# A change to a kernel

A Trainium2 kernel in raw Bass. Each change is traced through the code before it is run; then its result is given, and at the end why.

## The inputs

From the reference program:

~~~python
kernel_name = 'mk_xattn_ffn_d1_seqx_r4_17b2b6'
~~~

The reference program's inputs, by name, type and shape:

~~~text
x: float32 [1, 2048, 256]
ctx_1024: float32 [1, 1601, 256]
L0_xattn_w1: float32 [256, 1024]
L0_xattn_b1: float32 [1024]
L0_xattn_w2: float32 [1024, 256]
L0_xattn_b2: float32 [256]
L0_xattn_g1: float32 [256]
L0_xattn_beta1: float32 [256]
L0_xattn_g2: float32 [256]
L0_xattn_beta2: float32 [256]
L0_xattn_g3: float32 [256]
L0_xattn_beta3: float32 [256]
L0_ffn_wg: float32 [8, 256]
L0_ffn_w1: float32 [8, 512, 256]
L0_ffn_w3: float32 [8, 512, 256]
L0_ffn_w2: float32 [8, 256, 512]
~~~

## The kernel

This version passes the check below. Parts that the changes do not touch are left out, as marked.

~~~python
import numpy as np
import concourse.bass as bass
from concourse import mybir
from contextlib import ExitStack
F32, F16, U32, I32 = mybir.dt.float32, mybir.dt.float16, mybir.dt.uint32, mybir.dt.int32
ALU = mybir.AluOpType
ACT = mybir.ActivationFunctionType
X = mybir.AxisListType.X
P = 128
S, D = 2048, 256
L = 1601
DFF = 1024
NE, NI = 8, 512
# ... lines 14 to 21 left out
TB = 4
NB = NT // TB
# ... lines 24 to 32 left out
NP = KD * 2 + KI * D // CH
NJ = (TOP * S + NE * (P - 1)) // P
BL = NT
LISTS = (NE - 1) * BL + NJ
PW = 832
PARTS = ((0, 0), (0, 1), (1, 0))
def xattn_ffn_moe(nc, x, z, zT, w1, w2, wgT, we, b1, rows, out):
    with ExitStack() as ctx:
# ... lines 41 to 129 left out
        def inside(buf, at, shape, dt=F32):
            n = int(np.prod(shape[1:]))
            v = buf[:].rearrange("p a b -> p (a b)")[:, at:at + n].bitcast(dt)
# ... lines 133 to 151 left out
        names = """vec_in b1_in x_in0 x_in1 x_in2 x_in3 consts fill_made stage_in0 stage_in1 st_hi st_lo
# ... lines 153 to 159 left out
            m_stat m_agg m_var m_rstd m_h m_hhi m_hlo h_tr h_cp r_logit r_lg r_rk r_used r_dl r_exp r_cho r_rank r_slot r_rec
# ... lines 161 to 196 left out
        def wait(eng, name, n):
            eng.wait_ge(sm[name], n)
        def split_load(sp, piece, g, q):
# ... lines 200 to 204 left out
        def split_lo(dve, piece, g, q):
# ... lines 206 to 212 left out
                return
            if isinstance(s, int) and s == 0:
                fn(eng, expert_piece(0), N_SELF, 0)
                return
            fn(eng, expert_piece(s), 2 * s + (N_SELF - 1), 1)
            fn(eng, expert_piece(s + (second - 1)), 2 * s + N_SELF, 0)
        G_FF = N_SELF + LAST + NT
        per = -(-len(rest) // NB)
        def split_ff(fn, eng, j, some=None):
            for m, n in enumerate(rest[j * per:(j + 1) * per]):
                g = G_FF + j * per + m
                if some is None or m in some:
                    fn(eng, expert_piece(n), g, g % 2)
        def bridge_dve():
            nc.vector.memset(bridge[:, 0:1], 0.0)
        def bridge_pool(col):
            nc.gpsimd.tensor_tensor(bridge[:, col:col + 1], expo[:, 0:1], expo[:, 0:1], ALU.mult)
        def chunk_of(i):
            return -(-(i + 1) // 4)
        EARLY = 4
        S_CH = [0]
        for i in range(NT):
            S_CH.append(S_CH[-1] + chunk_of(i))
        C_CH = -(-L // CH)
        CW = [CH] * (C_CH - 1) + [L - CH * (C_CH - 1)]
        L0_STATS = {0: 2, 2: 3}
        L0_NORM = {1: 2, 3: 3}
# ... lines 240 to 246 stand in the diff
        def store_x1(sp, j):
            wait(sp, "n_x1", j + 1)
            sp.dma_start(out[j * TB * P:(j + 1) * TB * P, :].rearrange("(m p) d -> p m d", p=P),
                         y[:, j * TB:(j + 1) * TB, :]).then_inc(sm["x1_out"], 16)
        def store_h(sp, j):
            wait(sp, "m_hlo", j + 1)
            sp.dma_start(hrow[j * TB * P:(j + 1) * TB * P, :].rearrange("(m p) c -> p m c", p=P),
                         hs.rearrange("p m a d -> p m (a d)")).then_inc(sm["h_out"], 16)
        @block.sync
        def _(sp):
            def load_x(b, name):
                sp.dma_start(xin[:, b % 2], x[b * TB * P:(b + 1) * TB * P, :].rearrange("(m p) d -> p m d", p=P)
                             ).then_inc(sm[name + str(b % 2)], 16)
            for b in range(NB):
                sp.dma_start(y[:, b * TB:(b + 1) * TB, :],
                             x[b * TB * P:(b + 1) * TB * P, :].rearrange("(m p) d -> p m d", p=P)
                             ).then_inc(sm[f"x_in{b}"], 16)
            split_load(sp, pieces[0], 0, 0)
            split_load(sp, pieces[1], 1, 1)
            sp.dma_start(vec[:].rearrange("p a d -> p (a d)"), rows[:5 * D].partition_broadcast(P)).then_inc(sm["vec_in"], 16)
            sp.dma_start(b1c[:], b1).then_inc(sm["b1_in"], 16)
            wait(sp, "fill_made", 3)
            sp.dma_start(lists.rearrange("(p r) c -> p (r c)", p=P), fill.rearrange("p r c -> p (r c)")
                         ).then_inc(sm["fill_out"], 16)
            sp.dma_start(hrow[S:S + P, :], zero).then_inc(sm["fill_out"], 16)
            sp.dma_start(out[S:S + P, :], zero.bitcast(F32)).then_inc(sm["fill_out"], 16)
            for g in range(2, N_SELF):
                split_load(sp, pieces[g], g, g % 2)
            split_cross(split_load, sp, 0)
            split_cross(split_load, sp, 1)
# ... lines 277 to 279 left out
            for b in range(2):
                load_x(b, "x2_in")
            with sp.Fori(LOOP[0], LOOP[1] - 1, 2) as i:
                split_cross(split_load, sp, i)
                split_cross(split_load, sp, i + 1)
            for s in range(LOOP[1], NT):
                split_cross(split_load, sp, s)
            def load_rec(n, q):
                at = sp.value_load(tab[0:1, 1, bass.ds(n, 1)], min_val=0, max_val=LISTS - 1)
                sp.dma_start(rec[:, n, :], lists[bass.ds(at * P, P), :]).then_inc(sm[f"rec_in{q}"], 16)
            def load_recs(phase):
                blocks, n0, n1 = PHASES[phase]
                wait(sp, "r_tab", phase + 1)
                wait(sp, "rec_out", 16 * TOP * TB * blocks)
                looped = (n1 - n0) // 4 * 4 if n1 - n0 > 8 else 0
                if looped:
                    with sp.Fori(n0, n0 + looped - 3, 4) as n:
                        for q in range(4):
                            slot_ = (n0 + q) % 4
                            sp.wait_ge(sm[f"rec_in{slot_}"], 4 * n + 4 * (q - slot_))
                            load_rec(n + q, slot_)
                for n in range(n0 + looped, n1):
                    if n >= 4:
                        wait(sp, f"rec_in{n % 4}", 16 * (n // 4))
                    load_rec(n, n % 4)
            for j in range(NB):
                if j:
# ... lines 307 to 314 stand in the diff
            load_recs(1)
            load_recs(2)
            wait(sp, "e_add", 16 * NJ)
        @block.gpsimd
        def _(pool):
            g = nc.gpsimd
            inc = lambda r: r.then_inc(sm["consts"], 1)
            inc(g.memset(ident[:], 0.0))
            inc(g.memset(ident16[:], 0.0))
            inc(g.memset(mask[:], 0.0))
            inc(g.memset(expo[:], -0.5))
            inc(g.memset(ones[:], 1.0))
            inc(g.memset(tri[:], 1.0))
            wait(pool, "consts", 6)
            for t in (ident, ident16):
                inc(g.affine_select(out=t[:], in_=t[:], compare_op=ALU.not_equal, fill=1.0, base=0,
                                    pattern=[[-1, P]], channel_multiplier=1))
            inc(g.affine_select(out=mask[:], in_=mask[:], compare_op=ALU.is_ge, fill=MASKED, base=0,
                                pattern=[[-1, P]], channel_multiplier=1))
            def l0_rstd(b):
                wait(pool, "l0_var", b + 1)
                g.tensor_tensor(rstd4[:], veps4[:], expo[:], ALU.pow).then_inc(sm["l0_rstd"], 1)
            def l0_vlo(b):
                wait(pool, "l0_vhi", b + 1)
                g.tensor_tensor(yv[:, 1, b * TB:(b + 1) * TB, :], y[:, b * TB:(b + 1) * TB, :],
                                yv[:, 0, b * TB:(b + 1) * TB, :], ALU.subtract).then_inc(sm["l0_vlo"], 1)
            l0_rstd(0)
# ... lines 342 to 400 left out
            for i in range(LOOP[1], NT):
                c_step(i, i % 2)
            wait(pool, "c_y", NT)
            def bc(row, n=TB):
                return vec[:, row, :].unsqueeze(1).broadcast_to([P, n, D])
            def blk(j):
                return y[:, j * TB:(j + 1) * TB, :]
            def x_beta(j):
                wait(pool, f"x2_in{j % 2}", 16 * (j // 2 + 1))
                g.tensor_tensor(xin[:, j % 2], xin[:, j % 2], bc(1), ALU.add).then_inc(sm["f_xb"], 1)
            def y_b2(j):
                wait(pool, "f_ytr", j + 1)
                g.tensor_tensor(blk(j), blk(j), bc(4), ALU.add).then_inc(sm["n_yb"], 1)
            def rstd_of(pre, j):
                wait(pool, pre + "var", j + 1)
                g.tensor_tensor(rstd4[:], veps4[:], expo[:], ALU.pow).then_inc(sm[pre + "rstd"], 1)
            def scatter(j, ms):
                wait(pool, "r_slot", j + 1)
                wait(pool, "r_rec", TOP * (j + 1))
                for m in ms:
                    for c in range(TOP):
                        t = j * TB + m
                        g.indirect_dma_start(lists, bass.IndirectOffsetOnAxis(slots[:, c, t:t + 1], 0),
                                             recs[:, t, c, :], None).then_inc(sm["rec_out"], 16)
            wait(pool, "fill_out", 48)
            wait(pool, "vec_in", 32)
            x_beta(0)
# ... lines 428 to 437 stand in the diff
                    y_b2(j + 1)
                    rstd_of("n_", j)
            def phase_of(n):
                return [p for p, (_, n0, n1) in enumerate(PHASES) if n0 <= n < n1][0]
            def rows_of(p):
                return PHASES[p][0] * TB * P if p < 2 else S + P
            def gather(n):
                if n >= 2:
                    wait(pool, "e_xtr", n - 1)
                p = phase_of(n)
                wait(pool, "h_out", 16 * PHASES[p][0])
                wait(pool, f"rec_in{n % 4}", 16 * (n // 4 + 1))
                g.indirect_dma_start(xg[:, n % 2, :], None, hrow[:rows_of(p), :],
                                     bass.IndirectOffsetOnAxis(rec[:, n, 0:1], 0)).then_inc(sm[f"e_x{n % 2}"], 16)
            def add(n):
                p = phase_of(n)
                wait(pool, "x1_out", 16 * PHASES[p][0])
                wait(pool, "e_y", n + 1)
                if n:
                    wait(pool, "e_add", 16 * n)
                g.indirect_dma_start(out[:rows_of(p), :], bass.IndirectOffsetOnAxis(rec[:, n, 0:1], 0),
                                     ys[:, n % 2, :], None, compute_op=ALU.add).then_inc(sm["e_add"], 16)
            def recs_loaded(p):
                for q in range(4):
                    wait(pool, f"rec_in{q}", 16 * ((PHASES[p][2] - q + 3) // 4))
# ... lines 463 to 483 stand in the diff
            a = nc.scalar
            def copy(o, i):
                return a.activation(o, i, ACT.Copy)
            def l0_his(b):
                for k in range(KD):
                    wait(act_, "l0_tr", KD * b + k + 1)
                    copy(yT[:, 0, k, b * TB:(b + 1) * TB, :],
                         ps[2 + k][:].rearrange("p (m t) -> p m t", m=TB)).then_inc(sm["l0_hi"], 1)
                copy(yv[:, 0, b * TB:(b + 1) * TB, :], y[:, b * TB:(b + 1) * TB, :]).then_inc(sm["l0_vhi"], 1)
            def exps(pre, q, count, c, w):
                act_.wait_ge(sm[pre + "bias"], count)
                a.activation(prob[:, q, c * CH:c * CH + w], ps[c][:, :w], ACT.Exp, bias=nbias[:, q, :], scale=SM,
                             accum_out=esum[:, q, c:c + 1]).then_inc(sm[pre + "exp"], 1)
            def q_hi(t, q, k):
                act_.wait_ge(sm["c_qtr"], t + 1)
                copy(qT[:, q, 0, :, :], psT[k][:, P:P + D].rearrange("p (k t) -> p k t", k=KD)).then_inc(sm["c_qhi"], 1)
            def c_exps(t, q, c):
                exps("c_", q, t + 1, c, CW[c])
            grp = [0]
            def s_his(i, g):
                n = min(4, i + 1 - 4 * g)
                grp[0] += 1
                wait(act_, "s_tr", grp[0])
                copy(probT[:, i % 2, 0, 4 * g:4 * g + n, :],
                     psT[(grp[0] - 1) % 2][:, :n * P].rearrange("p (k t) -> p k t", k=n)).then_inc(sm["s_hi"], 1)
            def s_exps(i, c):
                exps("s_", i % 2, i + 1, c, min(CH, (i + 1) * P - c * CH))
# ... lines 511 to 570 left out
                a.activation(hid[:, f % 4, :], ps[f % 2][:], ACT.Relu, bias=b1c[:, f:f + 1],
                             scale=1.0 / WS).then_inc(sm["f_hi"], 1)
            def h_hi(j):
                wait(act_, "m_h", TB * (j + 1))
                if j:
                    wait(act_, "h_out", 16 * j)
                copy(hs[:, :, 0, :], h4).then_inc(sm["m_hhi"], 1)
            def h_copy(j):
                wait(act_, "h_tr", j + 1)
                for n in range(2):
                    copy(hT[:, 2 * n:2 * n + 2].rearrange("p m a k c -> p (m a k c)"),
                         ps[2 + n][:].bitcast(F16)).then_inc(sm["h_cp"], 1)
            def gates(j):
                wait(act_, "r_dl", j + 1)
                a.activation(ex[:], dl[:], ACT.Exp).then_inc(sm["r_exp"], 1)
            wait(act_, "b1_in", 16)
            y_hi(0)
            i = NT - 1
            c_his(i, i % 2, 0)
            c_his(i, i % 2, 1)
            relu(0, 0)
            relu(0, 1)
            c_his(i, i % 2, 2)
            c_his(i, i % 2, 3)
            relu(0, 2)
            relu(0, 3)
            split_cross(split_hi, act_, i)
# ... lines 598 to 613 stand in the diff
            def silu(n, q):
                act_.wait_ge(sm["e_up"], n + 1)
                a.activation(sil[:, q, :], ps[2 * q][:], ACT.Silu, scale=1.0 / WS).then_inc(sm["e_sil"], 1)
            def act_hi(n, q):
                act_.wait_ge(sm["e_tr"], n + 1)
                copy(actT[:, q, 0, :, :].rearrange("p k t -> p (k t)"), psT[q][:]).then_inc(sm["e_ahi"], 1)
            def e_step(n, q, nxt=True):
                silu(n, q)
                act_hi(n - 1, 1 - q)
                if nxt:
                    x_copy(n + 1, 1 - q)
            x_copy(0, 0)
            silu(0, 0)
# ... lines 627 to 632 stand in the diff
                x_copy(n + 1, 1 - n % 2)
                if n == H_AT - 1:
                    h_hi(NB - 1)
                if n == LOGITS_AT:
                    gates(NB - 1)
            with act_.Fori(E_LOOP, NJ - 2, 2) as n:
                e_step(n, 0)
                e_step(n + 1, 1)
            e_step(NJ - 1, 0, False)
            act_hi(NJ - 1, 0)
        @block.tensor
        def _(pe):
            t = nc.tensor
            def mm3(o, lhs, rhs, first, last):
                for n, (a, b) in enumerate(PARTS):
                    r = t.matmul(o, lhs(a), rhs(b), start=first and n == 0, stop=last and n == 2)
                return r
            def l0_trans(b):
                wait(pe, "l0_nrm", TB * (b + 1))
                if b:
                    wait(pe, "l0_lo", KD * b)
                for k in range(KD):
                    for m in range(TB):
                        r = t.transpose(ps[2 + k][:, m * P:(m + 1) * P], y[:, b * TB + m, k * P:(k + 1) * P], ident[:])
                    r.then_inc(sm["l0_tr"], 1)
            wait(pe, "consts", 9)
            l0_trans(0)
# ... lines 660 to 778 left out
                    c_scores(i + 1, 1 - q, (0, 1))
                c_trans(i, q, 2)
                if nxt:
                    c_scores(i + 1, 1 - q, (2, 3))
                c_pv(i, q, 0)
                c_trans(i, q, 3)
                if nxt2:
                    q_trans(i + 2, q, 1)
                c_pv(i, q, 1)
                c_pv(i, q, 2)
                c_pv(i, q, 3)
            for i in range(LOOP[0]):
                c_step(i, i % 2)
            with pe.Fori(LOOP[0], LOOP[1] - 1, 2) as i:
                c_step(i, 0)
                c_step(i + 1, 1)
            for i in range(LOOP[1], NT - 1):
                c_step(i, i % 2, i + 1 < NT, i + 2 < NT)
            def y_trans(j):
                wait(pe, "c_y", TB * (j + 1))
                wait(pe, "c_lo", 4 * (NT if j else NT - 1))
                if j:
                    wait(pe, "f_ylo", KD * j)
                for k in range(KD):
                    for m in range(TB):
                        r = t.transpose(psT[k][:, m * P:(m + 1) * P], y[:, j * TB + m, k * P:(k + 1) * P], ident[:])
                r.then_inc(sm["f_ytr"], 1)
# ... lines 806 to 811 stand in the diff
                        r = mm3(ps[f % 2][:], lambda a: w1s[:, a, k, f * P:(f + 1) * P], lambda b: ybT[:, b, k, :],
                                k == 0, k == KD - 1)
                    r.then_inc(sm["f_up"], 1)
            def down(j, m):
                if m == 0:
                    wait(pe, "f_lo", KF * (j + 1))
                n = j * TB + m
                if n >= 2:
                    wait(pe, "n_u", n - 1)
                for f in range(KF):
                    r = mm3(psO[m % 2][:, :D], lambda a: hidT[:, a, f, m * P:(m + 1) * P], lambda b: w2s[:, b, f, :],
                            f == 0, f == KF - 1)
                r.then_inc(sm["f_down"], 1)
            def h_trans(j):
                wait(pe, "m_hlo", j + 1)
                if j:
                    wait(pe, "r_rk", j)
                    wait(pe, "r_used", max(0, j - (NB - 3))) if j > NB - 3 else None
                for m in range(TB):
                    for a in range(2):
                        for k in range(KD):
                            c = ((m % 2) * 2 * KD + a * KD + k) * P
                            r = t.transpose(ps[2 + m // 2][:].bitcast(F16)[:, c:c + P],
                                            hs[:, m, a, k * P:(k + 1) * P], ident16[:])
                r.then_inc(sm["h_tr"], 1)
            def logits(j):
                wait(pe, "h_cp", 2 * (j + 1))
                for m in range(TB):
                    for k in range(KD):
                        r = mm3(ps[2][:, m * NE:(m + 1) * NE], lambda a: hT[:, m, a, k, :], lambda b: wgs[:, b, k, :],
                                k == 0, k == KD - 1)
                r.then_inc(sm["r_logit"], 1)
            def ranks(j):
                wait(pe, "consts", 19)
                wait(pe, "r_cho", j + 1)
                for m in range(TB):
                    n = j * TB + m
                    o = ps[3][:, m * NE:(m + 1) * NE]
                    r = t.matmul(o, tri[:], cho[:, n, :], start=True, stop=n == 0)
                    for b in range(n):
                        r = t.matmul(o, ones[:], cho[:, b, :], start=False, stop=b == n - 1)
                r.then_inc(sm["r_rank"], 1)
            def counts(p):
                tiles = PHASES[p][0] * TB
                for n in range(tiles):
                    r = t.matmul(ps[2][:, CH - NE:], ones[:], cho[:, n, :], start=n == 0, stop=n == tiles - 1)
                r.then_inc(sm["r_count"], 1)
            y_trans(0)
            i = NT - 1
            c_trans(i, i % 2, 0)
            c_trans(i, i % 2, 1)
            wait(pe, "st_lo", N_SELF)
            ups(0, (0, 1))
            c_trans(i, i % 2, 2)
            c_pv(i, i % 2, 0)
            c_trans(i, i % 2, 3)
            ups(0, (2, 3))
            for g in (1, 2, 3):
                c_pv(i, i % 2, g)
            for j in range(NB):
                ups(j, range(0 if j else EARLY, KF))
                if not j:
                    wait(pe, "c_u", NT)
# ... lines 875 to 890 stand in the diff
                if not (isinstance(n, int) and n < 4):
                    pe.wait_ge(sm["e_y"], n - 3)
                for b in range(2 * KD):
                    r = t.transpose(psO[q][:, D:].bitcast(F16)[:, b * P:(b + 1) * P], xg[:, q, b * P:(b + 1) * P],
                                    ident16[:])
                r.then_inc(sm["e_xtr"], 1)
            def e_ups(n, q):
                at = pe.value_load(tab[0:1, 0, bass.ds(n, 1)], min_val=0, max_val=(NE - 1) * NP)
                pe.wait_ge(sm["e_xcp"], n + 1)
                if not (isinstance(n, int) and n < 2):
                    pe.wait_ge(sm["e_act"], n - 1)
                for h in range(2):
                    for k in range(KD):
                        r = mm3(ps[2 * q + h][:], lambda a: xT[:, q, a * KD + k, :],
                                lambda b: ew[:, at + (k * 2 + h), b, :], k == 0, k == KD - 1)
                r.then_inc(sm["e_up"], 1)
            def e_trans(n, q):
                pe.wait_ge(sm["e_act"], n + 1)
                if not (isinstance(n, int) and n < 2):
                    pe.wait_ge(sm["e_alo"], n - 1)
                for k in range(KI):
                    r = t.transpose(psT[q][:, k * P:(k + 1) * P], act[:, q, k * P:(k + 1) * P], ident[:])
                r.then_inc(sm["e_tr"], 1)
            def e_downs(n, q, nxt=2):
                at = pe.value_load(tab[0:1, 0, bass.ds(n, 1)], min_val=0, max_val=(NE - 1) * NP)
                pe.wait_ge(sm["e_alo"], n + 1)
                if nxt:
                    pe.wait_ge(sm["e_xcp"], n + 1 + nxt)
                for k in range(KI):
                    r = mm3(psO[q][:, :D], lambda a: actT[:, q, a, k, :],
                            lambda b: ew[:, at + (2 * KD + k // 2), b, (k % 2) * D:(k % 2 + 1) * D],
# ... lines 922 to 929 stand in the diff
            e_ups(0, 0)
            x_trans(1, 1)
            e_ups(1, 1)
            e_trans(0, 0)
            x_trans(2, 0)
            def e_step(n, q, nxt=True, between=None, banks=None):
                if banks:
                    banks()
                e_ups(n, q)
                e_trans(n - 1, 1 - q)
                if between:
                    between()
# ... lines 942 to 956 stand in the diff
                e_step(n, 0)
                e_step(n + 1, 1)
            e_step(NJ - 1, 0, False)
            e_trans(NJ - 1, 0)
            e_downs(NJ - 2, 1, 0)
            e_downs(NJ - 1, 0, 0)
        @block.vector
        def _(dve):
            v = nc.vector
            links = [0]
            def link(ins):
                links[0] += 1
                ins.then_inc(sm["chain"], 1)
                dve.wait_ge(sm["chain"], links[0])
            def normalise(pre, src, q, i):
                dve.wait_ge(sm[pre + "rstd"], i + 1)
                v.tensor_scalar(nrm[:, q, :], src, mv[:, q, 0:1], rstd[:, q, :], ALU.subtract,
                                ALU.mult).then_inc(sm[pre + "nrm"], 1)
            def aggregate4(pre, b):
                for m in range(TB):
                    v.bn_aggr(mv4[:, m, :], stat4[:, m, :]).then_inc(sm[pre + "agg"], 1)
                wait(dve, pre + "agg", TB * (b + 1))
                v.tensor_scalar(veps4[:], mv4[:, :, 1], EPS, None, ALU.add).then_inc(sm[pre + "var"], 1)
            def normalise4(pre, src, dst, b, done):
                wait(dve, pre + "rstd", b + 1)
                for m in range(TB):
                    v.tensor_scalar(dst(m), src(m), mv4[:, m, 0:1], rstd4[:, m:m + 1], ALU.subtract,
# ... lines 984 to 1078 left out
            for i in range(NT):
# ... lines 1080 to 1102 left out
                for n in range(sum(SPLITS[:i]), sum(SPLITS[:i + 1])):
                    split_lo(dve, pieces[n], n, n % 2)
# ... lines 1105 to 1124 left out
            def c_step(i, q, nxt=True, nxt2=True):
# ... lines 1126 to 1141 left out
                split_cross(split_lo, dve, i)
# ... lines 1143 to 1188 left out
            def h_norm(j):
                normalise4("m_", lambda m: y[:, j * TB + m, :], lambda m: h4[:, m, :], j, "m_h")
            def h_lo(j):
                wait(dve, "m_hhi", j + 1)
                v.tensor_tensor(hs[:, :, 1, :], h4, hs[:, :, 0, :], ALU.subtract).then_inc(sm["m_hlo"], 1)
            recf = recs[:].bitcast(F32)
            def choose(j):
                wait(dve, "r_logit", j + 1)
                v.tensor_scalar(lg.rearrange("p m e -> p (m e)"), ps[2][:, :TB * NE], 1.0 / WS, None,
                                ALU.mult).then_inc(sm["r_lg"], 1)
                wait(dve, "r_lg", j + 1)
                for m in range(TB):
                    r = v.max(top[:, m, :], lg[:, m, :])
                link(r)
                for m in range(TB):
                    r = v.max_index(topi[:, m, :], top[:, m, :], lg[:, m, :])
                link(r)
                v.tensor_tensor(dl[:], top[:, :, 1], top[:, :, 0], ALU.subtract).then_inc(sm["r_dl"], 1)
                link(v.tensor_copy(topf[:], topi[:, :, 0:TOP]))
                for c in range(TOP):
                    r = v.tensor_tensor(oh[:, c], iota8[:].unsqueeze(1).broadcast_to([P, TB, NE]),
                                        topf[:, :, c].unsqueeze(2).broadcast_to([P, TB, NE]), ALU.is_equal)
                link(r)
                v.tensor_tensor(cho[:, j * TB:(j + 1) * TB, :], oh[:, 0], oh[:, 1], ALU.add).then_inc(sm["r_cho"], 1)
            def weigh(j):
                b = slice(j * TB, (j + 1) * TB)
                wait(dve, "r_exp", j + 1)
                link(v.tensor_scalar(den[:], ex[:], 1.0, WS, ALU.add, ALU.mult))
                v.reciprocal(recf[:, b, 0, 1], den[:]).then_inc(sm["r_rec"], 1)
                wait(dve, "r_rec", TOP * j + 1)
                v.tensor_tensor(recf[:, b, 1, 1], ex[:], recf[:, b, 0, 1], ALU.mult).then_inc(sm["r_rec"], 1)
            def place(j):
                wait(dve, "r_rank", j + 1)
                v.tensor_tensor(slot, ps[3][:, :TB * NE].rearrange("p (m e) -> p m e", m=TB),
                                ebase[:].unsqueeze(1).broadcast_to([P, TB, NE]), ALU.add).then_inc(sm["r_rk"], 1)
                wait(dve, "r_rk", j + 1)
                for c in range(TOP):
                    link(v.tensor_tensor(prod, slot, oh[:, c], ALU.mult))
                    link(v.tensor_reduce(slotf[:, c, :], prod, X, ALU.add))
                v.tensor_copy(slots[:, :, j * TB:(j + 1) * TB], slotf[:]).then_inc(sm["r_slot"], 1)
            def table_counts(p):
                wait(dve, "r_count", p + 1)
                cut = cuts if p == 2 else cutf
                v.tensor_tensor(used, ps[2][:, CH - NE:].unsqueeze(2).broadcast_to([P, NE, NT]),
                                cut[:].unsqueeze(1).broadcast_to([P, NE, NT]), ALU.is_gt).then_inc(sm["r_used"], 1)
                wait(dve, "r_used", p + 1)
            def table(p):
                _, n0, n1 = PHASES[p]
                nj, n = n1 - n0, NE - 1
                pa, ju, at = past[:, :nj, :], jump[:, :nj, :], slice(n0, n1)
                link(v.tensor_reduce(ntile[:], used, X, ALU.add))
                if p:
                    link(v.tensor_tensor(rem[:], ntile[:], taken[:], ALU.subtract))
                else:
                    link(v.tensor_copy(rem[:], ntile[:]))
                link(v.tensor_tensor(upto, rem[:].unsqueeze(1).broadcast_to([P, NE, NE]), tri8[:], ALU.mult))
                link(v.tensor_reduce(icum[:], upto, X, ALU.add))
                link(v.tensor_tensor(pa, icum[:, :n].unsqueeze(1).broadcast_to([P, nj, n]),
                                     jot[:, :nj].unsqueeze(2).broadcast_to([P, nj, n]), ALU.is_le))
                link(v.tensor_scalar(skip[:], rem[:], -1.0, float(BL), ALU.mult, ALU.add))
                if p:
                    link(v.tensor_tensor(more[:, :n], taken[:, 1:], taken[:, :n], ALU.subtract))
                    link(v.tensor_tensor(skip[:, :n], skip[:, :n], more[:, :n], ALU.add))
                link(v.tensor_tensor(ju, pa, skip[:, :n].unsqueeze(1).broadcast_to([P, nj, n]), ALU.mult))
                v.tensor_reduce(tabf[:, 1, at], ju, X, ALU.add)
                link(v.tensor_reduce(tabf[:, 0, at], pa, X, ALU.add))
                link(v.tensor_scalar(tab[:, 0, at], tabf[:, 0, at], float(NP), None, ALU.mult))
                if p:
                    v.scalar_tensor_tensor(tab[:, 1, at], tabf[:, 1, at], taken[:, 0:1], jot[:, :nj], ALU.add,
                                           ALU.add).then_inc(sm["r_tab"], 1)
                else:
                    v.tensor_tensor(tab[:, 1, at], tabf[:, 1, at], jot[:, :nj], ALU.add).then_inc(sm["r_tab"], 1)
                if p < 2:
                    wait(dve, "r_tab", p + 1)
                    link(v.tensor_tensor(more[:], rem[:], icum[:], ALU.subtract))
                    link(v.tensor_scalar(more[:], more[:], float(nj), 0.0, ALU.add, ALU.max))
                    if p:
                        link(v.tensor_tensor(more[:], more[:], rem[:], ALU.min))
                        link(v.tensor_tensor(taken[:], taken[:], more[:], ALU.add))
                    else:
                        link(v.tensor_tensor(taken[:], more[:], rem[:], ALU.min))
            y_lo(0)
            i, q = NT - 1, (NT - 1) % 2
            c_los(i, q, 0)
            c_los(i, q, 1)
            for f in ROWS:
                f("c_", i - 1, 1 - q)
            hid_lo(0, 0)
            hid_lo(0, 1)
            c_los(i, q, 2)
            sums("c_", q, C_CH, i, 4 * i + 4)
            c_norm(i - 1, 1 - q)
            c_los(i, q, 3)
            hid_lo(0, 2)
            hid_lo(0, 3)
            split_cross(split_lo, dve, i)
            for f in ROWS:
                f("c_", i, q)
            c_norm(i, q)
            for j in range(NB):
                for f in range(0 if j else EARLY, KF):
                    hid_lo(j, f)
                    if j:
                        if f == 0:
# ... lines 1293 to 1325 stand in the diff
                dve.wait_ge(sm["e_sil"], n + 1)
                v.scalar_tensor_tensor(act[:, q, :], ps[2 * q + 1][:], 1.0 / WS, sil[:, q, :], ALU.mult,
                                       ALU.mult).then_inc(sm["e_act"], 1)
            def act_lo(n, q):
                dve.wait_ge(sm["e_ahi"], n + 1)
                v.tensor_tensor(actT[:, q, 1, :, :].rearrange("p k t -> p (k t)"), psT[q][:],
                                actT[:, q, 0, :, :].rearrange("p k t -> p (k t)"), ALU.subtract).then_inc(sm["e_alo"], 1)
            def weighted(n, q):
                dve.wait_ge(sm["e_down"], n + 1)
                if not (isinstance(n, int) and n < 2):
                    dve.wait_ge(sm["e_add"], 16 * n - 16)
                v.tensor_scalar(ys[:, q, :], psO[q][:, :D], rec.bitcast(F32)[:, n, 1:2], None,
                                ALU.mult).then_inc(sm["e_y"], 1)
            def e_step(n, q):
                gated(n, q)
                act_lo(n - 1, 1 - q)
                weighted(n - 2, q)
            j = NB - 1
            gated(0, 0)
            x1_stats(j)
            gated(1, 1)
            x1_aggr(j)
            act_lo(0, 0)
            for n in range(2, E_LOOP):
                q = n % 2
# ... lines 1351 to 1363 stand in the diff
                if n == RANKS_AT:
                    table(2)
            with dve.Fori(E_LOOP, NJ - 2, 2) as n:
                e_step(n, 0)
                e_step(n + 1, 1)
            e_step(NJ - 1, 0)
            act_lo(NJ - 1, 0)
            weighted(NJ - 2, 1)
            weighted(NJ - 1, 0)
def kernel(**inputs):
    import concourse.bacc as bacc
    from concourse.bass_utils import run_bass_kernel_spmd
    a = {k: np.asarray(v) for k, v in inputs.items()}
    f = "L0_xattn_"
    ctx_ = a["ctx_1024"][0]
    w13 = np.stack([a["L0_ffn_w1"].transpose(0, 2, 1), a["L0_ffn_w3"].transpose(0, 2, 1)], axis=1)
    w13 = w13.reshape(NE, 2, KD, P, NI).transpose(0, 2, 1, 3, 4).reshape(NE, 2 * KD, P, CH)
    w2t = a["L0_ffn_w2"].transpose(0, 2, 1).reshape(NE, KI // 2, 2, P, D).transpose(0, 1, 3, 2, 4)
    arrays = {
        "x_in": a["x"][0],
        "z_in": ctx_,
        "zT_in": ctx_.T,
        "w1_in": a[f + "w1"],
        "w2_in": a[f + "w2"],
        "wgT_in": a["L0_ffn_wg"].T,
        "we_in": np.concatenate([w13, w2t.reshape(NE, KI // 2, P, CH)], axis=1).reshape(NE * NP, P, CH),
        "b1_in": a[f + "b1"].reshape(KF, P).T,
# ... lines 1391 to 1400 left out
~~~

## The check

Each version is built for the chip and then run in the instruction-level simulator with its race detector on. The run must end, and the outputs must be finite and agree with the reference within bounds. A version can fail by a data race, a semaphore race, a deadlock, NaN or inf, wrong values, a read of memory that it has not written, or a refusal by the build. The simulator fills memory that was never written with NaN and refuses most reads of bytes that still belong to an earlier tile.

## Change 1, to the kernel above

~~~diff
--- before.py
+++ after.py
@@ -240,7 +240,7 @@
         L0_TRANS = {0: 1, 2: 2, 4: 3}
         L0_VLO = {1: 1, 3: 2, 5: 3}
         SPLITS = [0, 0] + [2] * (NT - 2)
-        H_AT, LOGITS_AT, RANKS_AT = 4, 6, 8
+        RANKS2_AT, H_AT, LOGITS_AT, RANKS_AT = 2, 6, 8, 10
         E_LOOP = RANKS_AT + 2
         LOOP = (2, NT - 4)
         block = ctx.enter_context(nc.Block())
@@ -307,8 +307,9 @@
                     store_x1(sp, j - 1)
                     if j + 1 < NB:
                         load_x(j + 1, "x2_in")
+                split_ff(split_load, sp, j)
+                if j:
                     store_h(sp, j - 1)
-                split_ff(split_load, sp, j)
             load_recs(0)
             store_x1(sp, NB - 1)
             store_h(sp, NB - 1)
@@ -428,10 +429,10 @@
             x_beta(1)
             y_b2(0)
             for j in range(NB):
+                if j > 1:
+                    scatter(j - 2, range(TB))
                 if j:
                     rstd_of("m_", j - 1)
-                if j > 1:
-                    scatter(j - 2, range(TB))
                 if j + 1 < NB:
                     if j:
                         x_beta(j + 1)
@@ -463,21 +464,18 @@
             gather(0)
             gather(1)
             rstd_of("n_", NB - 1)
-            recs_loaded(0)
-            scatter(NB - 2, (0, 1))
             gather(2)
-            scatter(NB - 2, (2, 3))
             rstd_of("m_", NB - 1)
             for n in range(NJ):
                 if n + 3 < NJ:
                     gather(n + 3)
                 if n:
                     add(n - 1)
-                if n == RANKS_AT:
-                    recs_loaded(1)
-                    scatter(NB - 1, (0, 1))
-                if n == RANKS_AT + 1:
-                    scatter(NB - 1, (2, 3))
+                for j, at in ((NB - 2, RANKS2_AT), (NB - 1, RANKS_AT)):
+                    if n == at:
+                        recs_loaded(j - (NB - 2))
+                    if n in (at, at + 1):
+                        scatter(j, (0, 1) if n == at else (2, 3))
             add(NJ - 1)
         @block.scalar
         def _(act_):
@@ -598,16 +596,16 @@
             for j in range(NB):
                 for f in range(0 if j else EARLY, KF):
                     relu(j, f)
-                    if j and f == 5:
-                        h_hi(j - 1)
+                    if j > 1 and f == 1:
+                        gates(j - 2)
                 if j + 1 < NB:
                     y_hi(j + 1)
                 split_ff(split_hi, act_, j, (0, 1))
                 if j:
-                    h_copy(j - 1)
+                    h_hi(j - 1)
                 split_ff(split_hi, act_, j, (2, 3))
                 if j:
-                    gates(j - 1)
+                    h_copy(j - 1)
             def x_copy(n, q):
                 act_.wait_ge(sm["e_xtr"], n + 1)
                 copy(xT[:, q, :, :].rearrange("p b c -> p (b c)"), psO[q][:, D:].bitcast(F16)).then_inc(sm["e_xcp"], 1)
@@ -627,6 +625,8 @@
             x_copy(1, 1)
             for n in range(1, E_LOOP):
                 silu(n, n % 2)
+                if n == RANKS2_AT - 1:
+                    gates(NB - 2)
                 act_hi(n - 1, 1 - n % 2)
                 if n == H_AT:
                     h_copy(NB - 1)
@@ -806,6 +806,10 @@
             def ups(j, fs):
                 wait(pe, "f_ylo", KD * (j + 1))
                 for f in fs:
+                    if j > 1 and f == 2:
+                        ranks(j - 2)
+                        if j == NB - 1:
+                            counts(0)
                     if KF * j + f >= 2:
                         wait(pe, "f_hi", KF * j + f - 1)
                     for k in range(KD):
@@ -875,16 +879,12 @@
                 if j + 1 < NB:
                     y_trans(j + 1)
                 down(j, 0)
+                down(j, 1)
                 if j:
                     h_trans(j - 1)
-                down(j, 1)
+                down(j, 2)
                 if j:
                     logits(j - 1)
-                down(j, 2)
-                if j:
-                    ranks(j - 1)
-                    if j >= NB - 2:
-                        counts(j - (NB - 2))
                 down(j, 3)
             def x_trans(n, q):
                 pe.wait_ge(sm[f"e_x{q}"], 8 * (n - q) + 16)
@@ -922,8 +922,9 @@
                             k == 0, k == KI - 1)
                 r.then_inc(sm["e_down"], 1)
             wait(pe, "r_tab", 1)
-            wait(pe, "r_rk", NB - 1)
-            wait(pe, "r_used", 2)
+            wait(pe, "r_rk", NB - 2)
+            wait(pe, "r_used", 1)
+            wait(pe, "r_lg", NB - 1)
             wait(pe, "n_u", NT)
             wait(pe, "st_lo", G_FF + len(rest))
             x_trans(0, 0)
@@ -942,15 +943,16 @@
                 if nxt:
                     x_trans(n + 1, 1 - q)
                 e_downs(n - 2, q)
-            def routed():
-                ranks(NB - 1)
-                counts(2)
-            def routing_read():
-                wait(pe, "r_rk", NB)
-                wait(pe, "r_used", 3)
-            work = {H_AT: lambda: h_trans(NB - 1), LOGITS_AT: lambda: logits(NB - 1), RANKS_AT: routed}
-            read = {H_AT: lambda: wait(pe, "h_cp", 2 * NB), LOGITS_AT: lambda: wait(pe, "r_lg", NB),
-                    RANKS_AT: routing_read}
+            def routed(j):
+                ranks(j)
+                counts(j - (NB - 3))
+            def routing_read(j):
+                wait(pe, "r_rk", j + 1)
+                wait(pe, "r_used", j - (NB - 3) + 1)
+            work = {RANKS2_AT: lambda: routed(NB - 2), H_AT: lambda: h_trans(NB - 1),
+                    LOGITS_AT: lambda: logits(NB - 1), RANKS_AT: lambda: routed(NB - 1)}
+            read = {RANKS2_AT: lambda: routing_read(NB - 2), H_AT: lambda: wait(pe, "h_cp", 2 * NB),
+                    LOGITS_AT: lambda: wait(pe, "r_lg", NB), RANKS_AT: lambda: routing_read(NB - 1)}
             for n in range(2, E_LOOP):
                 e_step(n, n % 2, True, work.get(n), read.get(n - 1))
             with pe.Fori(E_LOOP, NJ - 2, 2) as n:
@@ -1293,33 +1295,32 @@
                             centre(j - 1)
                         if f == 1:
                             first_out(j - 1)
-                        if f == 2:
+                        if f == 2 and j > 1:
+                            weigh(j - 2)
+                            place(j - 2)
+                            if j == NB - 1:
+                                table_counts(0)
+                        if f == 3:
                             x1_stats(j - 1)
-                        if f == 3:
+                        if f == 4:
                             x1_aggr(j - 1)
-                        if f == 4:
-                            h_norm(j - 1)
-                        if f == 6:
-                            h_lo(j - 1)
                 if j + 1 < NB:
                     y_lo(j + 1)
+                else:
+                    table(0)
                 split_ff(split_lo, dve, j, (0, 1))
                 out_tile(j, 0)
-                split_ff(split_lo, dve, j, (2, 3))
+                if j:
+                    h_norm(j - 1)
                 out_tile(j, 1)
                 if j:
-                    choose(j - 1)
+                    h_lo(j - 1)
+                split_ff(split_lo, dve, j, (2, 3))
                 out_tile(j, 2)
                 if j:
-                    weigh(j - 1)
-                    place(j - 1)
-                if j >= NB - 2:
-                    table_counts(j - (NB - 2))
-                    if j < NB - 1:
-                        table(0)
+                    choose(j - 1)
                 out_tile(j, 3)
                 out_moments(j)
-            table(1)
             centre(NB - 1)
             first_out(NB - 1)
             def gated(n, q):
@@ -1351,13 +1352,16 @@
                 gated(n, q)
                 if n == LOGITS_AT:
                     choose(j)
-                if n == RANKS_AT:
-                    weigh(j)
-                    place(j)
-                    table_counts(2)
+                for b, at in ((NB - 2, RANKS2_AT), (NB - 1, RANKS_AT)):
+                    if n == at:
+                        weigh(b)
+                        place(b)
+                        table_counts(b - (NB - 3))
                 act_lo(n - 1, 1 - q)
                 weighted(n - 2, q)
-                if n == 2:
+                if n == RANKS2_AT:
+                    table(1)
+                if n == RANKS2_AT + 1:
                     h_norm(j)
                 if n == H_AT - 1:
                     h_lo(j)
~~~

### Trace

1. The hunks, in the diff's order.
 - Constants: `RANKS2_AT` = 2, `H_AT` 4→6, `LOGITS_AT` 6→8, `RANKS_AT` 8→10, so `E_LOOP` 10→12.
 - SP: `store_h(j-1)` moves behind `split_ff(split_load, sp, j)`; semaphores m_hlo, h_out.
 - Pool: `scatter(j-2)` goes before `rstd_of("m_", j-1)`; scatters of blocks 2 and 3 move to expert steps 2,3 and 10,11; lists, rec_out, rec_in.
 - ACT: `gates(j-2)` at f==1, `h_hi` and `h_copy` later, `gates(2)` at step 1; dl, ex, hs, hT.
 - PE: `ranks(j-2)` and `counts(0)` inside `ups` at f==2; `h_trans` after down 1, `logits` after down 2; preamble waits; work/read tables; ps[2], ps[3].
 - DVE: `weigh`/`place` one block later, `table(0)` at j=3, `table(1)` at step 2, `h_norm`/`h_lo` among the out tiles; mv4, rstd4, h4, oh, used, tab.

2. Constants. S=2048 and P=128, with `pattern` use of `NT` = 16 tiles and `TB` = 4, give NB=4, KF=8, KD=2; NJ = (4096+1016)//128 = 39. `Fori(E_LOOP, NJ - 2, 2)` runs 12, 14, ..., 36 and covers 12..37; `e_step(NJ - 1, 0, False)` covers 38, with even parity. All four work steps (2, 6, 8, 10) are even, and all read steps (3, 7, 9, 11) are below 12. Closed.

3. PE banks in the FFN loop. j=1: `h_trans(0)`, `logits(0)`. j=2: `ranks(0)` at f==2, `h_trans(1)`, `logits(1)`. j=3: `ranks(1)`, `counts(0)`, `h_trans(2)`, `logits(2)`. Does `ranks(j-2)` overwrite ps[3] before ACT's `h_copy(j-2)` read it? `logits(j-2)` was issued earlier on PE behind `wait(pe, "h_cp", 2 * (j + 1))`, so both copies had completed. Does `counts(0)` in ps[2] meet DVE reading logits there? `ranks(1)` waits r_cho 2, and `choose(1)` read ps[2] and waited r_lg before that. Does `h_trans(2)` overwrite ranks or counts still being read? It waits r_rk 2 and r_used max(0, 2-1)=1, exactly `place(1)` and `table_counts(0)`. `h_trans(1)` waits r_rk 1, and `ranks(0)` before it waited r_cho 1. ups use ps[0] and ps[1] only. Closed.

4. Expert banks. The preamble now waits r_rk 2, r_used 1, r_lg 3. The last readers of ps[2]/ps[3] are `choose(2)` (r_lg 3), `place(1)`, `table_counts(0)` and `h_copy(2)`, the last awaited by `logits(2)`. `e_ups(1, 1)` may then write. At n=2 `routed(2)` writes ps[3] and ps[2], which `e_ups(1,1)` filled: `e_trans(1, 1)` before it waits e_act 2, and gated(1) itself follows silu(1). At n=3 `routing_read(2)` waits r_rk 3 and r_used 2 before `e_ups(3,1)`. At n=6 `h_trans(3)` waits r_rk 3, r_used 2; at n=7 h_cp 8; at n=9 r_lg 4; at n=11 r_rk 4, r_used 3. Accumulation starts: each rank group finishes before the next group's start clears the bank's bits, as the Trainium skill's PSUM page requires. Closed.

5. Router buffers. Is dl overwritten before `gates` reads it? At j=2 DVE runs `weigh(0)` behind r_exp 1, later `choose(1)`. At j=3 `weigh(1)` waits r_exp 2 before `choose(2)`; `weigh(2)` at n=2 waits r_exp 3 before `choose(3)` at n=8. ex is rewritten only after r_dl of the next block, which follows the previous weigh on DVE's strict FIFO and its chain of links. oh: `place(j-2)` stands before `choose(j-1)` in every iteration, and n=2 before n=8. cho: counts(0) takes 8 tiles after r_cho 2, counts(1) 12 after r_cho 3. Closed.

6. hs, h4, hT. `h_hi(j)` waits h_out 16*j, so the store of the earlier block is done; ACT ran `h_copy(j-1)`, waiting h_tr, earlier, so PE's transposes are done too. `h_lo` waits m_hhi, so ACT has read h4 before the next `h_norm`. `h_copy(j)` follows h_tr, and PE issued `logits(j-1)` before that; matmuls complete in program order by the TensorE page. Where h4 and the scratch views lie, and what out_tile writes, is in left-out lines; the printed lines show no overlap.

7. mv4 and rstd4. `x1_aggr(j-1)` at f==4 fills mv4; `h_norm(j-1)` after out_tile(j,0) reads it; `out_moments(j)` follows. Could Pool write rstd4 for n_ first? `rstd_of("n_", j)` waits n_var j+1, which `out_moments(j)` supplies after h_norm. Closed, as far as out_tile's unseen body allows.

8. Progress through the FFN loop. At j=2: ACT relu(2,1), gates(0) on r_dl 1; PE ranks(0), then up 2; DVE hid_lo(2,2), weigh(0), place(0). Pool's scatter(0) now precedes rstd m(1), but place(0) at f==2 precedes x1_aggr(1) at f==4. Then DVE split_lo 0,1, out 0, h_norm, out 1, h_lo; PE has issued down 0 and 1 before `h_trans` waits m_hlo. ACT does split_hi 0,1, h_hi, split_hi 2,3, h_copy. Does SP block pieces on store_h? The loads now come first, and store_h(j-1) waits on an h_lo reached after pieces 0,1. down(j,2) waits for n_u 4j+1, which out 0 supplies. `choose` stands after out 2, behind logits after down 2. No cycle.

9. Expert progress and lists. `load_recs(0)` waits r_tab 1 and rec_out 256, the 16 scatters of blocks 0 and 1. Pool n=2: gather(5), add(1), `recs_loaded(0)`, half scatter(2); n=3 the rest. So no scatter of block 2 overlaps the reads of lists, and rec_out cannot be met by later scatters. The pair `recs_loaded(1)`/scatter(3) at n=10,11 mirrors it. DVE n=2 needs gates(2), which ACT issues at n=1; PE ranks(2) is issued before the wait at n=3.

10. Can phase 1 starve? SP reaches `load_recs(1)` only after `store_h(3)`, i.e. h_lo(3) at DVE n=5; h_hi(3) follows x_copy(6), so gather(6) must lie in phase 0. The PHASES line is left out. Phase 0 covers two blocks: 2048 entries, with at most 127 remainder per expert, leave (2048-1016)/128, just over 8 full tiles. With 8, gather(8) is asked for at Pool n=5 and waits for r_tab 2 (DVE n=2), rec_out 384 (Pool n=3) and SP; DVE n=5 needs only gather(6) and add(1) (`16 * n - 16` = 32). It closes with that size. If phase 2 starts at 16, gather(16) is asked for at Pool n=13, after scatters at n=10,11.

11. tab. `e_ups(8)` reads tab by value_load before its own waits. If phases 1 and 2 start at 8 and 16, PE's previous `x_trans(8)` waited for gather(8), hence rec_in, hence SP's r_tab 2; the same holds for n=16 through r_tab 3. Earlier loads touch other columns than table(1) writes. Closed.

12. Semaphore counts: h_out stores stay serial because h_hi(j) waits 16*j; `table_counts(b-(NB-3))` gives 1 and 2, and waits r_count 2 and 3 in PE's order.

13. Weighing. The riskiest new access is `routed(2)` writing ps[2]/ps[3] at step 2, closed by `e_trans`'s e_act 2 and by `routing_read` at step 3. Remaining doubt: hidden scratch aliases and the phase size. Nothing printed fails, so the forecast is a pass.

Verdict before the run: it passes the check (chance of passing: 80 in 100).

### Result

The version passed the check.

## Why change 1 passed

A near version deadlocked:

~~~text
DeadlockException: Deadlock detected!
simulate(): machine quiescent with 55 timeline(s) still parked — deadlock:
  core 0 I-195: parked on SemWait { wait: SyncWait { sync_type: semaphore, id: 188, ant_name: Some("m_hlo"), wait_mode: sem_ge_imm, wait_value: Some(1), wait_reg: None }, receive_overhead_ns: 0 }
  core 0 I-2149: parked on SemWait { wait: SyncWait { sync_type: semaphore, id: 109, ant_name: Some("stage_in1"), wait_mode: sem_ge_imm, wait_value: Some(480), wait_reg: None }, receive_overhead_ns: 8 }
[cut]
~~~

From that version to this one:

~~~diff
--- before.py
+++ after.py
@@ -308,6 +308,7 @@
                     if j + 1 < NB:
                         load_x(j + 1, "x2_in")
+                split_ff(split_load, sp, j)
+                if j:
                     store_h(sp, j - 1)
-                split_ff(split_load, sp, j)
             load_recs(0)
             store_x1(sp, NB - 1)
~~~

The easiest place to break is SP's order around `store_h(sp, j - 1)`. Its first line is `wait(sp, "m_hlo", j + 1)`, and DVE's `h_lo` increments `m_hlo`. The change moves `h_lo(j - 1)` from f==6, ahead of the block's weight splitting, to after `split_ff(split_lo, dve, j, (0, 1))`. On ACT, `h_hi` likewise moves behind `split_ff(split_hi, act_, j, (0, 1))`. Those splits consume pieces that SP loads, so SP must issue the loads before it waits for `m_hlo`. `split_ff(split_load, sp, j)` now stands first and does that.

The near version kept `store_h` first. At j=1 SP would wait for `m_hlo` 1, `h_lo(0)` would wait behind the splits, and the splits would wait for loads SP had not issued. Its message fits: one instruction is parked on `m_hlo` >= 1 and another on `stage_in1` >= 480. The engines are not named, so SP and a splitting engine are the likely pair; `h_trans(0)` also waits for `m_hlo` 1.

In the original kernel `store_h` also preceded the loads. There `h_hi` at f==5 and `h_lo` at f==6, both ahead of the splits, made it safe. The rule comes from the code: each engine's stream waits in program order. A run on the chip was not run.

The trace in hindsight. The forecast was right. Step 8 decided it: it asks "Does SP block pieces on store_h?" and closes with "The loads now come first", which is exactly the order that separates this version from the near one. Step 13 names `routed(2)` as the riskiest access instead, but the near run bears on step 8. Step 5 ("8 tiles"), step 9 ("rec_out 256") and step 10 ("With 8") rest on the left-out PHASES line; steps 6 and 7 rest on the left-out views and `out_tile`. The pass shows that no failure arose from these in the simulated run, without confirming the assumed sizes.

To carry over. When a producer such as `h_lo` is moved behind work fed by another engine's loads, check that the loading engine issues those loads before it waits on that producer's semaphore.
